# A change to a kernel

A Trainium2 kernel in raw Bass. Each change is traced through the code before it is run; then its result is given, and at the end why.

## The inputs

From the reference program:

~~~python
kernel_name = 'mk_prb_d1_jaxref_r2_8f5741'
~~~

The reference program's inputs, by name, type and shape:

~~~text
L0_attn_x: float32 [2, 4096, 512]
L0_attn_qkv_weight: float32 [1536, 512]
L0_attn_proj_weight: float32 [512, 512]
L0_attn_proj_bias: float32 [512]
L0_ffn_enc_w: float32 [512, 1024]
L0_ffn_enc_b: float32 [1024]
L0_ffn_s2c_w: float32 [1024, 64]
L0_ffn_s2c_b: float32 [64]
L0_ffn_r_w1: float32 [64, 64]
L0_ffn_r_b1: float32 [64]
L0_ffn_r_w2: float32 [64, 8]
L0_ffn_r_b2: float32 [8]
L0_ffn_e_w1: float32 [8, 64, 512]
L0_ffn_e_b1: float32 [8, 512]
L0_ffn_e_w2: float32 [8, 512, 64]
L0_ffn_e_b2: float32 [8, 64]
L0_ffn_c2s_w: float32 [64, 1024]
L0_ffn_c2s_b: float32 [1024]
L0_ffn_dec_w: float32 [1024, 512]
L0_ffn_dec_b: float32 [512]
L0_ffn_ln_g: float32 [512]
L0_ffn_ln_b: float32 [512]
~~~

## The kernel

This version passes the check below. Parts that the changes do not touch are left out, as marked.

~~~python
from contextlib import ExitStack
import concourse.bass as bass
from concourse import mybir
ALU = mybir.AluOpType
ACT = mybir.ActivationFunctionType
AX = mybir.AxisListType
F32 = mybir.dt.float32
F32R = mybir.dt.float32r
I32 = mybir.dt.int32
P = 128
BATCH, SEQ, DIM = 2, 4096, 512
TOK = BATCH * SEQ
BLK = 512
NB = TOK // BLK
NT = BLK // P
TT = TOK // P
KC = DIM // P
HID = 1024
HC = HID // P
MOE = 64
NE = 8
EH = 512
EC = EH // P
NJ = NE * EC
HEADS, HD = 32, 16
HG = P // HD
LN_EPS = 1e-5
DEN_EPS = 1e-15
VW = 2 * P + 2
VROW = 3 * P
NS = 2 * TOK // BLK + NE - 1
E1A, E2, B2, E1B = 0, EH, 2 * EH, 2 * EH + P
EW = 3 * EH + P
BIAS_ROWS = 80
COLUMNS = (("enc_b", HC), ("c2s_b", HC), ("e_b1", NJ), ("r_b1", 1), ("s2c_b", 1), ("r_b2", NE))
COLS = sum(n for _, n in COLUMNS)
SMALL = P + NE + P
KV_ORDER = (14, 15, 8, 9, 10, 11, 12, 13, 0, 1, 2, 3, 4, 5, 6, 7)
def wait(eng, sem, value):
    if value > 0:
        eng.wait_ge(sem, value)
def f32(ap):
    return ap.bitcast(F32)
class Sems(dict):
    def __init__(self, nc, ctx):
        super().__init__()
        self.nc, self.ctx = nc, ctx
    def __missing__(self, name):
        self[name] = self.ctx.enter_context(self.nc.semaphore(name))
        return self[name]
class Memory(dict):
    def __init__(self, nc):
        super().__init__()
        self.nc, self.placed, self.floor = nc, [], (nc.sbuf_base + 31) // 32 * 32
    def put(self, stages, name, shape, dt=F32):
        size = 4
        for n in shape[1:]:
            size *= n
        step = 512 if size >= 512 else 32
        size = (size + 31) // 32 * 32
        taken = sorted((a, b) for a, b, s in self.placed if set(s) & set(stages))
        at = (self.floor + step - 1) // step * step
        for a, b in taken:
            if at + size <= a:
                break
            at = max(at, (b + step - 1) // step * step)
        assert at + size <= self.nc.sbuf_usable_end, (name, at + size)
        self.placed.append((at, at + size, stages))
        self[name] = self.nc.alloc_sbuf_tensor_at(name, list(shape), dt, offset=at)
        return at
    def split(self, stages, name, shape):
        self.put(stages, name + "_h", shape, F32R)
        at = self.put(stages, name + "_l", shape, F32R)
        self[name + "_raw"] = self.nc.alloc_sbuf_tensor_at(name + "_raw", list(shape), F32, offset=at)
def pass3(pe, out, w_hi, w_lo, x_hi, x_lo, start, stop):
# ... lines 76 to 81 stand in the diff
    put("ABCcD", "ident", [P, P])
    put("ABCcD", "cols", [P, COLS])
    put("ABCcD", "ones", [P, 2], F32R)
    put("ABCcD", "half_down", [P, NT])
    put("ABCcD", "eps", [P, NT])
    put("ABCcD", "eps4", [P, NT])
    put("ABCcD", "held", [P, NT])
    for n in ("st", "mv"):
        put("ABCcD", n, [P, NT, 6 if n == "st" else 2])
    put("ABCcD", "ve", [P, NT])
    put("ABCcD", "rs", [P, NT])
    for n in ("w1", "w2"):
        put("BCcD", n, [P, TT])
    for n in ("idx1", "idx2"):
        put("BCcD", n, [P, TT], I32)
    put("BCc", "eidx", [P, NS], I32)
    split("CcD", "dec", [P, HC, DIM])
    split("CcD", "wq", [P, KC, DIM])
    put("CcD", "c2s", [P, HID], F32R)
    put("CcD", "ln_g", [P, DIM])
    put("CcD", "bias", [P, DIM])
    for s in range(BATCH):
        stages = "BCcD" if s else "CcD"
        for n in ("mh", "ml"):
            put(stages, f"{n}{s}", [P, KC, DIM], F32R)
        put(stages, f"ks{s}", [P, DIM])
    split("A", "enc", [P, KC, HID])
    put("A", "s2c", [P, HC, P], F32R)
    put("A", "s2c_raw", [P, HC, P])
    for i in range(2):
        put("AB", f"xs{i}", [P, 2, KC, BLK], F32R)
    split("AB", "wk", [P, KC, DIM])
    split("AB", "wv", [P, KC, DIM])
    put("AB", "ctok", [P, TT, P])
    put("AB", "lg", [P, TT, NE])
    for i in range(2):
        put("A", f"x{i}", [P, NT, DIM])
    put("A", "sp_t", [P, 2, BLK])
    put("A", "sph", [P, 3, BLK], F32R)
    put("A", "spl", [P, 3, BLK], F32R)
    for n in ("cont", "rh"):
        put("A", n, [P, BLK])
        put("A", n + "h", [P, BLK], F32R)
# ... lines 125 to 133 left out
    for i in range(2):
        put("A", f"e1_raw{i}", [P, EH])
        put("A", f"e2_raw{i}", [P, EC, MOE])
# ... lines 137 to 150 left out
    put("B", "picked", [P, TT, NE], F32R)
    for i in range(2):
        put("B", f"sc{i}", [P, TT + 32, NE])
    for n in ("m1", "m2", "s1", "s2"):
        put("B", n, [P, TT])
    put("AB", "w8", [P, NE])
    put("AB", "trif", [P, P])
    put("B", "tri", [P, P], F32R)
    put("AB", "tri8", [P, NE, NE])
    put("AB", "j512", [P, BLK // 32])
    put("AB", "g512", [P, NS])
    put("B", "cmp", [P, NE, BLK // 32])
    put("B", "nt", [P, NE])
    put("B", "prod", [P, NE, NE])
    put("B", "base", [P, NE])
    put("B", "late", [P, NS, NE])
    put("B", "lates", [P, NS])
    put("BCc", "wt0", [P, EW], F32R)
    put("BCc", "gt0", [P, NT, P])
    put("BCc", "cl", [P, 2, BLK], F32R)
    for i in range(3):
        put("Cc", f"wt{i + 1}", [P, EW], F32R)
        put("Cc", f"yo{i}", [P, NT, MOE])
    for i in range(1, 3):
        put("Cc", f"gt{i}", [P, NT, P])
    put("Cc", "ch", [P, 2, BLK], F32R)
    put("Cc", "hidh", [P, 4, BLK], F32R)
    put("Cc", "hidl", [P, 4, BLK], F32R)
    put("Cc", "eo", [P, 2, BLK])
    put("c", "c2s_raw", [P, HID])
    put("Cc", "bias2", [P, 2, DIM])
    put("cD", "xsd", [P, 2, KC, BLK], F32R)
    put("D", "rate", [P, 2, BLK])
    put("D", "rateh", [P, 3, BLK], F32R)
    put("D", "ratel", [P, 3, BLK], F32R)
    put("D", "q", [P, 2, DIM])
    put("D", "qk", [P, HEADS, HD + 1])
    put("D", "qn", [P, 2, DIM])
    put("D", "qnh", [P, NT, KC, P], F32R)
    put("D", "qnl", [P, NT, KC, P], F32R)
    for i in range(3):
        put("D", f"xd{i}", [P, NT, DIM])
    for i in range(2):
        put("D", f"out{i}", [P, NT, DIM])
    for n in ("ga", "gb"):
        put("D", n, [P, 2, NT, MOE])
    put("D", "half", [P, NT, MOE])
    put("D", "mo", [P, NT, 2, MOE])
# ... lines 199 to 208 left out
def key_value(pe, T, S, bank, xs, t, name):
    o = slice(t * P, (t + 1) * P)
    for c in range(KC):
        pe.matmul(bank[:, :], xs[:, 0, c, o], T[f"w{name}_h"][:, c, :], start=(c == 0), stop=False)
        pe.matmul(bank[:, :], xs[:, 0, c, o], T[f"w{name}_l"][:, c, :], start=False, stop=False)
        k = pe.matmul(bank[:, :], xs[:, 1, c, o], T[f"w{name}_h"][:, c, :], start=False, stop=(c == KC - 1))
    k.then_inc(S[f"{name}_done"], 1)
def front(nc, d, T, S, both):
    with ExitStack() as ctx:
        psum = [ctx.enter_context(nc.psum_tensor("A_" + n, [P, 512], F32)) for n in
                ("T0", "T1", "S", "R", "C", "L")]
        bE, bT, (bS, bR, bC, bL) = both, psum[0:2], psum[2:6]
        x, xs = [T["x0"], T["x1"]], [T["xs0"], T["xs1"]]
# ... lines 222 to 231 left out
        def _(sp):
# ... lines 233 to 237 left out
            def load_expert(e):
# ... lines 239 to 241 left out
                sp.dma_start(T[f"e2_raw{e % 2}"][:, :, :], d["e_w2"][:, e * EC * MOE:(e + 1) * EC * MOE]
                             .rearrange("p (j n) -> p j n", n=MOE)).then_inc(S[f"e_in{e % 2}"], 16)
            def store_expert(e):
# ... lines 245 to 248 left out
                sp.dma_start(ew[0:MOE, E1B:E1B + EH], f32(es[0:MOE, 0:EH])).then_inc(S[f"es_stored{e % 2}"], 16)
                sp.dma_start(ew[:, E2:B2 + 2], f32(es[:, EH:2 * EH + 2])).then_inc(S[f"es_stored{e % 2}"], 16)
                sp.dma_start(ew[MOE + 2:P, E1B:E1B + EH], T["zt"][MOE + 2:P, :]).then_inc(S["rows_stored"], 16)
                for r, b1 in enumerate((T["b1h"], T["b1l"])):
                    sp.dma_start(ew[MOE + r, E1B:E1B + EH].rearrange("(j n) -> j n", n=P),
# ... lines 254 to 261 left out
            for i in range(NB):
# ... lines 263 to 265 left out
                sp.dma_start(d["xs"][i], f32(xs[i % 2][:, :, :, :])).then_inc(S[f"xs_stored{i % 2}"], 16)
# ... lines 267 to 270 left out
                if i == 2:
                    sp.wait_ge(S["consts"], CONSTS)
                    sp.dma_start(d["slots"].rearrange("(p a b) c -> p a (b c)", p=P, b=NT),
                                 T["zt"][:, :].unsqueeze(1).broadcast_to([P, NS, BLK])).then_inc(S["rows_stored"], 16)
# ... lines 275 to 286 left out
        def _(pool):
# ... lines 288 to 317 left out
            pool.iota(T["g512"][:, :], pattern=[[BLK, NS]], base=0, channel_multiplier=0,
# ... lines 319 to 322 left out
        def _(act):
            def turn(i, c):
# ... lines 325 to 328 left out
                act.activation(xs[i % 2][:, 0, c, :], bT[c % 2][:, :], ACT.Copy).then_inc(S["xh_out"], 1)
# ... lines 330 to 348 left out
            def router(i):
                act.wait_ge(S["rt1_done"], i + 1)
                wait(act, S["rhl_out"], i)
                act.activation(T["rh"][:, :], bR[:, :], ACT.Relu, bias=T["r_b1"]).then_inc(S["rh_out"], 1)
                act.wait_ge(S["ctok_out"], i + 1)
                act.activation(T["ctok"][:, i * NT:(i + 1) * NT, MOE:P], T["ctok"][:, i * NT:(i + 1) * NT, 0:MOE],
# ... lines 355 to 360 left out
            act.activation(T["s2c"][:, :, 0:MOE], T["s2c_raw"][:, :, 0:MOE], ACT.Copy).then_inc(S["wh_out"], 1)
            act.wait_ge(S["cols_in"], 16)
            act.wait_ge(S["prepared"], 3)
            for i in range(NB):
                for m in range(HC):
# ... lines 366 to 382 left out
                    if i >= 8 and m == 4:
# ... lines 384 to 388 left out
                        act.activation(es2[:, :, 0:MOE], raw2[:, :, :], ACT.Copy).then_inc(S["esh_out"], 1)
# ... lines 390 to 392 left out
        def _(pe):
            def turn(i, c):
# ... lines 395 to 397 left out
                for t in range(NT):
                    k = pe.transpose(bT[c % 2][:, t * P:(t + 1) * P], x[i % 2][:, t, c * P:(c + 1) * P], ident[:, :])
                k.then_inc(S["turned"], 1)
            def encode(i, m):
                wait(pe, S["sp_out"], i * HC + m - 1)
                s = slice(m * P, (m + 1) * P)
                for c in range(KC):
                    if m == 0:
                        pe.wait_ge(S["xl_out"], i * KC + c + 1)
                        if i == 0:
                            pe.wait_ge(S["wl_out"], c + 1)
                    k = pass3(pe, bE[m % 2][:, :], T["enc_h"][:, c, s], T["enc_l"][:, c, s], xs[i % 2][:, 0, c, :],
                              xs[i % 2][:, 1, c, :], c == 0, c == KC - 1)
# ... lines 411 to 419 left out
            def router(i):
                pe.wait_ge(S["contl_out"], i + 1)
                wait(pe, S["rh_out"], i)
                pass3(pe, bR[:, :], T["r1h"][:, :], T["r1l"][:, :], T["conth"][:, :], T["contl"][:, :], True, True)\
# ... lines 424 to 431 left out
            def logits(i):
# ... lines 433 to 437 left out
                for t in range(NT):
                    s = slice(t * P, (t + 1) * P)
# ... lines 440 to 443 left out
            for i in range(NB):
                for m in range(HC):
                    encode(i, m)
                    if i == 0 and m == 1:
                        pe.wait_ge(S["wl_out"], KC + 1)
# ... lines 449 to 471 left out
            pe.wait_ge(S["wl_out"], KC + 1 + 2 * KC)
            pe.wait_ge(S["sp_out"], NB * HC)
            key_value(pe, T, S, bE[0], xs[0], 0, "k")
            content(NB - 1, HC - 1)
            key_value(pe, T, S, bE[1], xs[0], 0, "v")
# ... lines 477 to 479 left out
        def _(dve):
# ... lines 481 to 494 left out
            def turn(i, c):
                dve.wait_ge(S["xh_out"], i * KC + c + 1)
                dve.tensor_tensor(xs[i % 2][:, 1, c, :], bT[c % 2][:, :], f32(xs[i % 2][:, 0, c, :]), ALU.subtract)\
                    .then_inc(S["xl_out"], 1)
            def weights(n, c, at):
                dve.wait_ge(S["wh_out"], at)
                dve.tensor_tensor(T[n + "_l"][:, c, :], T[n + "_raw"][:, c, :], f32(T[n + "_h"][:, c, :]), ALU.subtract)\
                    .then_inc(S["wl_out"], 1)
# ... lines 503 to 515 left out
            def router(i):
# ... lines 517 to 520 left out
                dve.tensor_tensor(T["rhh"][MOE:P, :], T["rh"][MOE:P, :], f32(T["rhh"][MOE:P, :]), ALU.subtract)\
                    .then_inc(S["rhl_out"], 1)
                dve.wait_ge(S["ctr_done"], i + 1)
                dve.tensor_reduce(T["ctok"][:, i * NT:(i + 1) * NT, 0:MOE],
# ... lines 525 to 547 left out
            dve.tensor_tensor(T["s2c"][:, :, MOE:P], T["s2c_raw"][:, :, 0:MOE], f32(T["s2c"][:, :, 0:MOE]), ALU.subtract)\
                .then_inc(S["wl_out"], 1)
            for i in range(NB):
                for m in range(HC):
# ... lines 552 to 565 left out
                    if i == 0 and m == 2:
                        dve.wait_ge(S["s2c_summed"], 1)
                        dve.scalar_tensor_tensor(out=T["s2c_b"][0:MOE, :], in0=bL[0:MOE, 0:1], scalar=0.5,
                                                 in1=T["s2c_b"][0:MOE, :], op0=ALU.mult, op1=ALU.add)
                        dve.tensor_scalar(T["s2c_b"][MOE:P, :], bL[MOE:P, 0:1], 0.5, None, ALU.mult)\
# ... lines 571 to 603 left out
                    if i >= 8 and m == 5:
# ... lines 605 to 609 left out
                        dve.tensor_tensor(es[MOE:P, 0:EH], raw1[MOE:P, :], f32(es[MOE:P, 0:EH]), ALU.subtract)\
                            .then_inc(S["es_out"], 1)
                        dve.tensor_copy(f32(es[:, 2 * EH:2 * EH + 2]), T["b2t"][:, e:e + 1].broadcast_to([P, 2]))
                        dve.tensor_tensor(es2[:, :, MOE:P], raw2[:, :, :], f32(es2[:, :, 0:MOE]), ALU.subtract)\
# ... lines 614 to 630 left out
def spread_pe(pe, T, S, k, bank):
    pe.wait_ge(S["total_out"], KC * (k + 1))
    for g in range(KC):
        m = pe.transpose(bank[:, g * P:(g + 1) * P], T["total"][:, g, 2 * P:2 * P + 1].broadcast_to([P, P]), T["ident"][:, :])
    m.then_inc(S["ks_done"], 1)
def spread_act(act, T, S, s, k, bank):
    act.wait_ge(S["ks_done"], k + 1)
    act.activation(T[f"ks{s}"][:, :], bank[:, :], ACT.Copy).then_inc(S["ks_out"], 1)
def turn_dve(dve, T, S, k, bank):
    dve.wait_ge(S["vth_out"], k + 1)
    dve.tensor_tensor(T["vtl"][:, :, :], bank[:, :].rearrange("p (g n) -> p g n", g=KC), f32(T["vth"][:, :, :]),
                      ALU.subtract).then_inc(S["vtl_out"], 1)
def project_pe(pe, T, S, k, g, bank):
    pe.wait_ge(S["vtl_out"], k + 1)
    pass3(pe, bank[:, :], T["vth"][:, g, :], T["vtl"][:, g, :], T["wp_h"][:, g, :], T["wp_l"][:, g, :], True, True)\
        .then_inc(S["m_done"], 1)
def project_act(act, T, S, s, k, g, bank):
    act.wait_ge(S["m_done"], k * KC + g + 1)
    act.activation(T[f"mh{s}"][:, g, :], bank[:, :], ACT.Copy).then_inc(S["mh_out"], 1)
def project_dve(dve, T, S, s, k, g, bank):
    dve.wait_ge(S["mh_out"], k * KC + g + 1)
    dve.tensor_tensor(T[f"ml{s}"][:, g, :], bank[:, :], f32(T[f"mh{s}"][:, g, :]), ALU.subtract)\
        .then_inc(S["ml_out"], 1)
def turn_pe(pe, T, S, k, bank):
    pe.wait_ge(S["numm_out"], k + 1)
    for g in range(KC):
        m = pe.transpose(bank[:, g * P:(g + 1) * P], T["numm"][:, g, :], T["ident"][:, :])
    m.then_inc(S["vt_done"], 1)
def turn_act(act, T, S, k, bank):
    act.wait_ge(S["vt_done"], k + 1)
    act.activation(T["vth"][:, :, :], bank[:, :].rearrange("p (g n) -> p g n", g=KC), ACT.Copy)\
        .then_inc(S["vth_out"], 1)
def dispatch_dve(dve, T, S):
# ... lines 664 to 718 left out
    then(dve.tensor_tensor(T["late"][:, :, :], T["g512"][:, :].unsqueeze(2).broadcast_to([P, NS, NE]),
                           T["base"][:, :].unsqueeze(1).broadcast_to([P, NS, NE]), ALU.is_ge))
# ... lines 721 to 742 left out
def keyvalue(nc, d, T, S, both):
    with ExitStack() as ctx:
        psum = [ctx.enter_context(nc.psum_tensor("B_" + n, [P, 512], F32)) for n in
                ("KV2", "A0", "A1", "A2", "A3", "X")]
        bK, bA, bX = both + psum[0:1], psum[1:5], psum[5]
        xs = [T["xs0"], T["xs1"]]
# ... lines 749 to 753 left out
        def _(sp):
            sp.dma_start(T["wp_raw"][:, :, :], d["wqp"][1].rearrange("p (c n) -> p c n", c=KC)).then_inc(S["w_in0"], 16)
            for p in range(2, NB):
                sp.wait_ge(S["v_done"], (p - 2) * NT + NT)
                sp.dma_start(f32(xs[p % 2][:, :, :, :]), d["xs"][KV_ORDER[p]]).then_inc(S[f"xsb_in{p % 2}"], 16)
# ... lines 759 to 797 left out
        def _(act):
# ... lines 799 to 812 left out
            for n in range(TT):
# ... lines 814 to 817 left out
                if n == X_RANK:
                    act.wait_ge(S["count_done"], 1)
                    act.activation(T["pos"][:, :, :], bX[:, :].rearrange("p (t e) -> p t e", e=NE), ACT.Copy)\
                        .then_inc(S["count_out"], 1)
                if n == X_CNT:
                    act.wait_ge(S["count_done"], 2)
                    act.wait_ge(S["b_consts"], 2)
                    act.activation(T["sc0"][:, 32:32 + TT, :], bX[:, :].rearrange("p (t e) -> p t e", e=NE), ACT.Copy)\
# ... lines 826 to 830 left out
                if n == X_TURN:
                    turn_act(act, T, S, 0, bX)
                if X_M <= n < X_M + KC:
                    project_act(act, T, S, 1, 0, n - X_M, bX)
                if n == X_KS:
                    spread_act(act, T, S, 1, 0, bX)
            totals(1)
        @block.tensor
        def _(pe):
            def project(n, name):
# ... lines 841 to 849 left out
                key_value(pe, T, S, bK[use % 3], xs[p % 2], t, name)
            def outer(n):
# ... lines 852 to 857 left out
                for g in range(KC):
                    s = slice(g * P, (g + 1) * P)
# ... lines 860 to 863 left out
            for n in range(TT):
# ... lines 865 to 869 left out
                if n == X_RANK:
                    pe.wait_ge(S["picked_out"], 1)
                    pe.wait_ge(S["tri_out"], 4)
                    pe.matmul(bX[:, :], T["tri"][:, :], T["picked"][:, :, :].rearrange("p t e -> p (t e)"), start=True,
                              stop=True).then_inc(S["count_done"], 1)
                if n == X_CNT:
                    pe.wait_ge(S["count_out"], 1)
                    pe.matmul(bX[:, :], T["ones"][:, 0:1].broadcast_to([P, P]),
                              T["picked"][:, :, :].rearrange("p t e -> p (t e)"), start=True, stop=True)\
                        .then_inc(S["count_done"], 1)
                if n == X_TURN:
                    pe.wait_ge(S["count_out"], 2)
                    turn_pe(pe, T, S, 0, bX)
                if X_M <= n < X_M + KC:
                    wait(pe, S["ml_out"], n - X_M)
                    project_pe(pe, T, S, 0, n - X_M, bX)
                if n == X_KS:
                    pe.wait_ge(S["ml_out"], KC)
                    spread_pe(pe, T, S, 0, bX)
# ... lines 889 to 892 left out
        def _(dve):
# ... lines 894 to 910 left out
            for i in range(2):
                dve.tensor_copy(T["cl"][MOE:P, i, :], f32(T["ones"][MOE:P, 0:1]).broadcast_to([MOE, BLK]))\
                    .then_inc(S["cl_ones"], 1)
            dispatch = dispatch_dve(dve, T, S)
            for n in range(TT):
                key(n)
                if n < RANK_AT or X_CNT < n < CLOSE_AT:
                    next(dispatch, None)
                    next(dispatch, None)
                if n == CLOSE_AT:
                    dve.wait_ge(S["b_consts"], 5)
                    close_products(dve, T, S, 0)
                value(n)
                if n == X_TURN:
                    turn_dve(dve, T, S, 0, bX)
                if 20 <= n < 20 + KC:
                    c = n - 20
                    dve.wait_ge(S["wh_out"], W_WP + c + 1)
                    dve.tensor_tensor(T["wp_l"][:, c, :], T["wp_raw"][:, c, :], f32(T["wp_h"][:, c, :]), ALU.subtract)\
                        .then_inc(S["wl_out"], 1)
                if X_M <= n < X_M + KC:
# ... lines 932 to 942 stand in the diff
        LAST = NS * EC
        M_AT, KS_AT, m_bank = (4, 5, 6, 7), 8, (bO[1], bY, bT, bY)
        DEC = [("dec", c) for c in range(HC)] + [("wq", c) for c in range(KC)]
        block = ctx.enter_context(nc.Block())
        @block.sync
        def _(sp):
            def next_slots(g):
                if g >= 3:
                    sp.wait_ge(S["tin_done"], g - 2)
                load_slots(sp, d, T, S, g)
            def next_expert(g):
                if g >= 4:
                    sp.wait_ge(S["e2_done"], (g - 4) * EC + EC)
                    sp.wait_ge(S["eo_out"], g - 3)
                load_expert(sp, d, T, S, g)
            def store(g):
                sp.wait_ge(S["yo_out"], g + 1)
                sp.dma_start(d["eo"][g * BLK:(g + 1) * BLK, :].rearrange("(p j) c -> p j c", j=NT), yo[g % 3][:, :, :])\
                    .then_inc(S[f"eo_stored{g % 3}"], 16)
            next_slots(1)
            for g in range(1, NS):
                next_expert(g)
                if g + 1 < NS:
                    next_slots(g + 1)
                if g == 2:
                    sp.dma_start(T["dec_raw"][:, :, :], d["dec_w"][:, :].rearrange("p (c n) -> p c n", n=DIM))\
                        .then_inc(S["w_in1"], 16)
                    sp.dma_start(T["wq_raw"][:, :, :], d["wqp"][0].rearrange("p (c n) -> p c n", c=KC))\
                        .then_inc(S["w_in2"], 16)
                    sp.dma_start(T["bias2"][:, :, :], d["bias2"][:, :, :]).then_inc(S["vec_in"], 16)
                    sp.dma_start(T["ln_g"][:, :], d["ln_g"][:, :]).then_inc(S["vec_in"], 16)
                if g == 8:
                    sp.wait_ge(S["ks_out"], BATCH)
                    sp.wait_ge(S["m_done"], BATCH * KC)
                    sp.dma_start(T["c2s_raw"][:, :], d["c2s_w"][:, :]).then_inc(S["w_in3"], 16)
                    sp.dma_start(f32(T["xsd"][:, :, :, :]), d["xs"][0]).then_inc(S["xsd_in"], 16)
                if g >= 6:
# ... lines 980 to 987 stand in the diff
            pool.tensor_tensor(T["bias"][:, :], T["bias2"][:, 0, :], T["bias2"][:, 1, :], ALU.add)
        @block.scalar
        def _(act):
            def matrix(n):
                if n == 2:
                    turn_act(act, T, S, 1, bY)
                if n in M_AT:
                    g = M_AT.index(n)
                    project_act(act, T, S, 0, 1, g, m_bank[g])
                if n == KS_AT:
                    spread_act(act, T, S, 0, 1, bY)
            def content(g):
                act.wait_ge(S["tin_done"], g + 1)
                if g >= 2:
                    act.wait_ge(S["e1_done"], (g - 2) * EC + EC)
                act.activation(ch[:, g % 2, :], bT[:, :], ACT.Copy).then_inc(S["ch_out"], 1)
            def close(g):
                act.wait_ge(S["e2_done"], g * EC + EC)
                wait(act, S["tout_done"], g - 1)
                act.activation(eo[:, g % 2, :], bO[g % 2][:, :], ACT.Identity, bias=f32(wt[g % 4][:, B2:B2 + 1]))\
                    .then_inc(S["eo_out"], 1)
            content(0)
            for n in range(LAST + LAG):
                g, j = divmod(n, EC)
                if j == 0 and g + 1 < NS:
                    content(g + 1)
                if j == 2 and 1 <= g <= NS:
                    close(g - 1)
                if n < LAST:
                    act.wait_ge(S["e1_done"], n + 1)
                    wait(act, S["e2_done"], n - 3)
                    act.activation(hidh[:, n % 4, :], bH[n % 4][:, :], ACT.Relu).then_inc(S["hidh_out"], 1)
# ... lines 1020 to 1028 left out
        def _(pe):
            def matrix(n):
                if n == 2:
                    turn_pe(pe, T, S, 1, bY)
# ... lines 1033 to 1039 left out
                if n == KS_AT:
                    pe.wait_ge(S["ml_out"], BATCH * KC)
                    spread_pe(pe, T, S, 1, bY)
            def turn_in(g):
# ... lines 1044 to 1047 left out
                for t in range(NT):
                    k = pe.transpose(bT[:, t * P:(t + 1) * P],
                                     gt[g % 3][:, t, :], T["ident"][:, :])
                k.then_inc(S["tin_done"], 1)
            def turn_out(g):
# ... lines 1053 to 1056 left out
                for t in range(NT):
                    k = pe.transpose(bY[:, t * P:(t + 1) * P], eo[:, g % 2, t * P:(t + 1) * P], T["ident"][:, :])
                k.then_inc(S["tout_done"], 1)
            def first(n):
# ... lines 1061 to 1069 left out
                o = slice(E1A + j * P, E1A + (j + 1) * P)
                b = slice(E1B + j * P, E1B + (j + 1) * P)
                pe.matmul(bH[n % 4][:, :], w[:, o], ch[:, g % 2, :], start=True, stop=False)
                pe.matmul(bH[n % 4][:, :], w[:, b], cl[:, g % 2, :], start=False, stop=True).then_inc(S["e1_done"], 1)
            def second(n):
                g, j = divmod(n, EC)
                o = slice(E2 + j * P, E2 + (j + 1) * P)
                pe.wait_ge(S["hidl_out"], n + 1)
                if j == 0:
                    wait(pe, S["eo_out"], g - 1)
                    if g == 1:
                        pe.wait_ge(S["ml_out"], KC + 1)
                pe.matmul(bO[g % 2][:, :], wt[g % 4][:, o], hidh[:, n % 4, :], start=(j == 0), stop=False)
                pe.matmul(bO[g % 2][:, :], wt[g % 4][:, o], hidl[:, n % 4, :], start=False, stop=(j == EC - 1))\
                    .then_inc(S["e2_done"], 1)
            turn_in(0)
            for n in range(LAST + LAG):
                g, j = divmod(n, EC)
                if n >= LAG:
                    second(n - LAG)
                if n < LAST:
                    first(n)
                matrix(n)
                if j == 0 and g + 1 < NS:
# ... lines 1094 to 1099 stand in the diff
        def _(dve):
            def matrix(n):
                if n == 2:
                    turn_dve(dve, T, S, 1, bY)
                if n in M_AT:
                    g = M_AT.index(n)
                    project_dve(dve, T, S, 0, 1, g, m_bank[g])
            def content(g):
                dve.wait_ge(S["ch_out"], g + 1)
                if g >= 2:
                    dve.wait_ge(S["e1_done"], (g - 2) * EC + EC)
                dve.tensor_tensor(cl[0:MOE, g % 2, :], bT[0:MOE, :], f32(ch[0:MOE, g % 2, :]), ALU.subtract)\
                    .then_inc(S["cl_out"], 1)
            def close_tile(g):
                dve.wait_ge(S["tout_done"], g + 1)
                wait(dve, S[f"eo_stored{g % 3}"], 16 * (g // 3))
                dve.tensor_reduce(yo[g % 3][:, :, :], bY[:, :].rearrange("p (t h c) -> p t c h", t=NT, h=2), AX.X, ALU.add)\
                    .then_inc(S["yo_out"], 1)
            content(0)
            close_products(dve, T, S, 1)
            for n in range(LAST + LAG):
                g, j = divmod(n, EC)
                if j == 0 and g + 1 < NS:
                    content(g + 1)
                if n < LAST:
                    dve.wait_ge(S["hidh_out"], n + 1)
                    wait(dve, S["e2_done"], n - 3)
                    dve.scalar_tensor_tensor(out=hidl[:, n % 4, :], in0=bH[n % 4][:, :], scalar=0.0,
                                             in1=f32(hidh[:, n % 4, :]), op0=ALU.max, op1=ALU.subtract)\
                        .then_inc(S["hidl_out"], 1)
                matrix(n)
                if j == 1 and g >= 2:
                    close_tile(g - 2)
                if j == 3 and 2 <= g < 2 + len(DEC):
                    name, c = DEC[g - 2]
                    dve.wait_ge(S["wh_out"], W_DEC + g - 1)
                    dve.tensor_tensor(T[name + "_l"][:, c, :], T[name + "_raw"][:, c, :], f32(T[name + "_h"][:, c, :]),
                                      ALU.subtract).then_inc(S["wl_out"], 1)
                if j == 3 and g == 16:
                    dve.wait_ge(S["wh_out"], W_C2S + 1)
                    dve.tensor_tensor(T["c2s"][MOE:P, :], T["c2s_raw"][MOE:P, :], f32(T["c2s"][MOE:P, :]), ALU.subtract)\
# ... lines 1141 to 1151 stand in the diff
        ga, gb, half, mo, midh, midl = (T[n] for n in ("ga", "gb", "half", "mo", "midh", "midl"))
        heads = [P, HEADS, HD]
        def stages(i):
            return 0 <= i < NB, i + 1 < NB, 1 <= i
        block = ctx.enter_context(nc.Block())
        @block.sync
        def _(sp):
            def load_xs(i):
                sp.wait_ge(S["q_done"], i * NT)
                sp.dma_start(f32(xs[:, :, :, :]), d["xs"][i]).then_inc(S["xsd_in"], 16)
            def load_x(i):
                wait(sp, S["added"], (i - 2) * NT)
                sp.dma_start(x[i % 3][:, :, :], d["x"][i * NT:(i + 1) * NT, :, :].rearrange("t p c -> p t c"))\
                    .then_inc(S[f"xd_in{i % 3}"], 16)
            def store(i, t):
                sp.wait_ge(S["added"], i * NT + t + 1)
                sp.dma_start(out_dram[i * NT + t], out[i % 2][:, t, :]).then_inc(S[f"stored{i % 2}"], 16)
            sp.dma_start(out[0][:, 1, :], d["dec_b"][:, :]).then_inc(S["vec_in"], 16)
            load_x(0)
# ... lines 1171 to 1183 left out
        def _(pool):
# ... lines 1185 to 1188 left out
                pool.wait_ge(S["ve_out"], NB + i + 1)
                pool.tensor_tensor(T["rs"][:, :], T["ve"][:, :], T["half_down"][:, :], ALU.pow).then_inc(S["rs_out"], 1)
            def scale_tile(t):
                o = slice(t, t + 1)
                pool.wait_ge(S["mv_out"], (2 * NB - 1) * NT + t + 1)
                if t == 0:
                    pool.wait_ge(S["added"], (NB - 1) * NT)
                pool.tensor_tensor(T["ve"][:, o], T["mv"][:, t, 1:2], T["eps4"][:, o], ALU.add).then_inc(S["ve_out"], 1)
                pool.wait_ge(S["ve_out"], 2 * NB + t)
                pool.tensor_tensor(T["rs"][:, o], T["ve"][:, o], T["half_down"][:, o], ALU.pow).then_inc(S["rs_out"], 1)
            def gather(i, k):
                t, second = divmod(k, 2)
                n = i * NT + t
                if k == 0:
                    wait(pool, S["mo_out"], (i - 1) * NT)
                pool.indirect_dma_start((gb if second else ga)[:, i % 2, t, :], None, d["eo"][:, :],
                                        bass.IndirectOffsetOnAxis(ap=T["idx2" if second else "idx1"][:, n:n + 1], axis=0))\
                    .then_inc(S[f"g_in{i % 2}"], 16)
            def residual(i, t):
# ... lines 1208 to 1218 stand in the diff
                has_dec, has_att, has_norm = stages(i)
                for s in range(NT + 1):
                    if has_att and s:
                        pool.wait_ge(S["q_out"], (i + 1) * NT + s)
                        residual(i + 1, s - 1)
                    if has_att and s < NT:
                        pool.wait_ge(S["ratel_out"], i * HC + s + 2)
                        gather(i + 1, 2 * s)
                        gather(i + 1, 2 * s + 1)
                    if s == 1 and has_norm:
                        scale(i - 1)
            for t in range(NT):
                scale_tile(t)
        @block.scalar
        def _(act):
            def query(i, t):
                n = i * NT + t
                act.wait_ge(S["q_done"], n + 1)
                wait(act, S["qn_out"], n - 1)
                act.activation(q[:, n % 2, :], bX[t % 2][:, :], ACT.Relu).then_inc(S["q_out"], 1)
            def turned(i, t):
# ... lines 1240 to 1242 left out
                act.activation(qnh[:, t, :, :], bR[:, :].rearrange("p (g n) -> p g n", g=KC), ACT.Copy)\
                    .then_inc(S["qnh_out"], 1)
            def middle(i):
                act.wait_ge(S["mid_done"], i + 1)
                wait(act, S["c2s_done"], i * HC)
                act.activation(midh[:, :], bY[:, :], ACT.Copy).then_inc(S["midh_out"], 1)
            def rates(i, k):
# ... lines 1250 to 1252 left out
                act.activation(rate[:, k % 2, :], bY[:, :], ACT.Tanh, bias=T["c2s_b"][:, k:k + 1], scale=0.5)\
# ... lines 1254 to 1263 left out
                act.activation(out[i % 2][:, t, :], out[i % 2][:, t, :], ACT.Tanh, scale=0.25).then_inc(S["dec_out"], 1)
            for i in range(-1, NB):
                has_dec, has_att, has_norm = stages(i)
                for s in range(HC):
                    if has_att:
                        if 1 <= s <= NT:
                            query(i + 1, s - 1)
                        if 2 <= s <= NT + 1:
                            turned(i + 1, s - 2)
                    if has_dec and s + 1 < HC:
                        rates(i, s + 1)
                    if has_att and s == HC - 2:
                        middle(i + 1)
                    if has_att and s == HC - 1:
                        rates(i + 1, 0)
                if has_dec:
                    for t in range(NT):
                        decoded(i, t)
        @block.tensor
# ... lines 1283 to 1300 stand in the diff
                wait(pe, S["qnl_out"], n)
                for g in range(KC):
                    k = pe.transpose(bR[:, g * P:(g + 1) * P], qn[:, n % 2, g * P:(g + 1) * P], T["ident"][:, :])
                k.then_inc(S["turn_done"], 1)
            def attend(i, t):
                n = i * NT + t
                mh, ml = (T[f"{v}{i * BLK // SEQ}"] for v in ("mh", "ml"))
                if t >= 2:
                    pe.wait_ge(S["res_out"], n - 1)
                else:
                    pe.wait_ge(S["prod_out"], i * NT + t + 3)
                pe.wait_ge(S["qnl_out"], n + 1)
                for g in range(KC):
                    pe.matmul(bX[t % 2][:, :], qnh[:, t, g, :], mh[:, g, :], start=(g == 0), stop=False)
                    pe.matmul(bX[t % 2][:, :], qnh[:, t, g, :], ml[:, g, :], start=False, stop=False)
                    k = pe.matmul(bX[t % 2][:, :], qnl[:, t, g, :], mh[:, g, :], start=False, stop=(g == KC - 1))
                k.then_inc(S["y_done"], 1)
            def middle(i):
                pe.wait_ge(S["mo_out"], i * NT + NT)
                wait(pe, S["rate_out"], i * HC)
                for t in range(NT):
                    k = pe.transpose(bY[:, t * P:(t + 1) * P], mo[:, t, :, :].rearrange("p h c -> p (h c)"),
                                     T["ident"][:, :])
                k.then_inc(S["mid_done"], 1)
            def rates(i, k):
# ... lines 1326 to 1328 left out
                s = slice(k * P, (k + 1) * P)
                pe.matmul(bY[:, :], T["c2s"][:, s], midh[:, :], start=True, stop=False)
                pe.matmul(bY[:, :], T["c2s"][:, s], midl[:, :], start=False, stop=True).then_inc(S["c2s_done"], 1)
            def decoder_sum():
                one = T["ones"][:, 0:1].broadcast_to([P, P])
                for c in range(HC):
                    pe.matmul(bD[0][:, :], one, T["dec_h"][:, c, :], start=(c == 0), stop=False)
                    k = pe.matmul(bD[0][:, :], one, T["dec_l"][:, c, :], start=False, stop=(c == HC - 1))
                k.then_inc(S["dec_summed"], 1)
            def decoder(i, k, tiles=range(NT)):
                n = i * HC + k
                pe.wait_ge(S["ratel_out"], n + 1)
                for t in tiles:
                    o = slice(t * P, (t + 1) * P)
# ... lines 1343 to 1347 left out
                    pe.matmul(bD[t][:, :], rateh[:, n % 3, o], T["dec_h"][:, k, :], start=(k == 0), stop=False)
                    pe.matmul(bD[t][:, :], rateh[:, n % 3, o], T["dec_l"][:, k, :], start=False, stop=False)
                    m = pe.matmul(bD[t][:, :], ratel[:, n % 3, o], T["dec_h"][:, k, :], start=False, stop=(k == HC - 1))
# ... lines 1351 to 1354 left out
            for i in range(-1, NB - 1):
                has_dec, has_att, has_norm = stages(i)
                for s in range(HC):
                    if has_dec:
# ... lines 1359 to 1362 left out
                    if has_dec:
# ... lines 1364 to 1394 left out
        def _(dve):
            def mixture(i):
# ... lines 1397 to 1402 left out
                for t in range(NT):
                    n = i * NT + t
                    wide = [P, 2, MOE]
                    dve.wait_ge(S["half_out"], n + 1)
                    dve.scalar_tensor_tensor(out=mo[:, t, :, :], in0=gb[:, i % 2, t, :].unsqueeze(1).broadcast_to(wide),
                                             scalar=T["w2"][:, n:n + 1],
                                             in1=half[:, t, :].unsqueeze(1).broadcast_to(wide),
                                             op0=ALU.mult, op1=ALU.add).then_inc(S["mo_out"], 1)
            def products(i, t):
                n = i * NT + t
                dve.wait_ge(S["q_out"], n + 1)
                dve.scalar_tensor_tensor(out=qk[:, :, 0:HD], in0=bX[t % 2][:, :].rearrange("p (h d) -> p h d", d=HD),
# ... lines 1415 to 1421 left out
            def share(i, t):
# ... lines 1423 to 1425 left out
                dve.tensor_tensor(qn[:, n % 2, :].rearrange("p (h d) -> p h d", d=HD),
                                  q[:, n % 2, :].rearrange("p (h d) -> p h d", d=HD),
                                  T["rc"][:, :].unsqueeze(2).broadcast_to(heads), ALU.mult).then_inc(S["qn_out"], 1)
            def turned(i, t):
                n = i * NT + t
                dve.wait_ge(S["qnh_out"], n + 1)
                dve.tensor_tensor(qnl[:, t, :, :], bR[:, :].rearrange("p (g n) -> p g n", g=KC), f32(qnh[:, t, :, :]),
                                  ALU.subtract).then_inc(S["qnl_out"], 1)
            def residual(i, t):
# ... lines 1435 to 1437 left out
                dve.tensor_tensor(x[i % 3][:, t, :], bX[t % 2][:, :], x[i % 3][:, t, :], ALU.add)\
                    .then_inc(S["res_out"], 1)
            def middle(i):
                dve.wait_ge(S["midh_out"], i + 1)
                dve.tensor_tensor(midl[:, :], bY[:, :], f32(midh[:, :]), ALU.subtract).then_inc(S["midl_out"], 1)
# ... lines 1443 to 1447 left out
            def decoded(i, t):
                dve.wait_ge(S["dec_done"], i * NT + t + 1)
                wait(dve, S[f"stored{i % 2}"], 16 * NT * (i // 2))
                dve.tensor_tensor(out[i % 2][:, t, :], bD[t][:, :], T["dec_row"][:, :], ALU.add).then_inc(S["biased"], 1)
# ... lines 1452 to 1474 left out
                                         in1=x[i % 3][:, t, :], op0=ALU.mult, op1=ALU.add).then_inc(S["added"], 1)
            def decoder_sum():
                dve.wait_ge(S["dec_summed"], 1)
                dve.wait_ge(S["vec_in"], 48)
                dve.scalar_tensor_tensor(out=T["dec_row"][:, :], in0=out[0][:, 1, :], scalar=2.0, in1=bD[0][:, :],
                                         op0=ALU.mult, op1=ALU.add).then_inc(S["row_out"], 1)
            dve.memset(qk[:, :, HD:HD + 1], DEN_EPS)
            for i in range(-1, NB):
                has_dec, has_att, has_norm = stages(i)
                for s in range(HC):
                    if has_att:
                        if s == 0 and i >= 0:
                            residual(i, NT - 1)
                        if 1 <= s <= NT:
                            products(i + 1, s - 1)
                        if 2 <= s <= NT + 1:
                            turned(i + 1, s - 2)
                        if 1 <= s <= NT:
# ... lines 1493 to 1499 stand in the diff
                    if has_dec and s + 1 < HC:
                        rates(i, s + 1)
                    if has_norm:
                        if s == 0:
                            stats(i - 1, 0)
                            stats(i - 1, 1)
                        if s == 1:
                            stats(i - 1, 2)
                            stats(i - 1, 3)
                        if 3 <= s <= 6:
                            norm(i - 1, s - 3)
                    if has_att and s == HC - 2:
                        middle(i + 1)
                    if has_att and s == HC - 1:
                        rates(i + 1, 0)
                    if has_norm and s >= HC - 2:
                        add(i - 1, 2 * s - 12)
                        add(i - 1, 2 * s - 11)
                    if not has_dec and s == NT:
                        decoder_sum()
                if has_att and has_dec:
# ... lines 1521 to 1528 left out
                    add(last, 0)
                gather_stats(t)
                if 1 <= t < NT - 1:
                    decoded(last, t + 1)
                norm(last, t)
                if t == 2:
                    add(last, 1)
                    add(last, 2)
            add(last, 3)
def build(nc, d, out_dram):
    d = dict(d)
    d["xs"] = nc.dram_tensor("xs_scratch", [NB, P, 2, KC, BLK], F32).ap()
    d["ew"] = nc.dram_tensor("ew_scratch", [NE, P, EW], F32).ap()
    d["slots"] = nc.dram_tensor("slots_scratch", [NS * BLK, P], F32).ap()
    d["eo"] = nc.dram_tensor("eo_scratch", [NS * BLK, MOE], F32).ap()
    with ExitStack() as ctx:
        S = Sems(nc, ctx)
        T = place(nc)
        with ExitStack() as banks:
# ... lines 1548 to 1555 stand in the diff
    from concourse.bass_utils import run_bass_kernel_spmd
    a = {k.removeprefix("L0_ffn_").removeprefix("L0_attn_"): np.asarray(v) for k, v in inputs.items()}
    def chunked(m):
        c = m.shape[0] // P
        return m.reshape(c, P, -1).transpose(1, 0, 2).reshape(P, -1)
    def every(v):
        return np.broadcast_to(v.reshape(1, -1), (P, v.size))
    def twice(m):
        return np.concatenate([m, m], axis=0)
    qkv_t = a["qkv_weight"].T
    vectors = {
        "enc_b": a["enc_b"].reshape(HC, P).T,
        "c2s_b": a["c2s_b"].reshape(HC, P).T,
        "e_b1": a["e_b1"].reshape(NJ, P).T,
        "r_b1": twice(a["r_b1"].reshape(MOE, 1)),
        "s2c_b": twice(a["s2c_b"].reshape(MOE, 1)),
        "r_b2": every(a["r_b2"]),
    }
    host = {
        "x": a["x"].reshape(TOK // P, P, DIM),
        "enc_w": chunked(a["enc_w"]),
        "s2c_w": np.concatenate([chunked(a["s2c_w"]).reshape(P, HC, MOE)] * 2, axis=2).reshape(P, HC * P),
        "e_w1": twice(a["e_w1"].transpose(1, 0, 2).reshape(MOE, NE * EH)),
        "e_w2": chunked(a["e_w2"].reshape(NE * EH, MOE)),
# ... lines 1580 to 1600 left out
~~~

## The check

Each version is built for the chip and then run in the instruction-level simulator with its race detector on. The run must end, and the outputs must be finite and agree with the reference within bounds. A version can fail by a data race, a semaphore race, a deadlock, NaN or inf, wrong values, a read of memory that it has not written, or a refusal by the build. The simulator fills memory that was never written with NaN and refuses most reads of bytes that still belong to an earlier tile. The race detector takes semaphore waits and drains, with what follows from them, as order. Queue order serves between TensorE's matmuls and transposes, except in the row-tile case below; on another engine it does not order a compute instruction's write after an earlier compute instruction's read, whatever the distance. It also counts as data races, when nothing orders them, two engines on one PSUM bank and 32-partition quadrant, reads included; two matmuls from different row tiles of one tiling mode into one bank and quadrant; and two Pool instructions in which different Q7 cores both read or both write the same 16 partitions, the cores being counted from each operand's start partition. A wait on an engine's compute instruction covers its earlier compute instructions. Most reads of SBUF or PSUM bytes last written under another tensor's name are refused, padding included.

## Change 1, to the kernel above

~~~diff
--- before.py
+++ after.py
@@ -76,6 +76,14 @@
     pe.matmul(out, w_hi, x_hi, start=start, stop=False)
     pe.matmul(out, w_lo, x_hi, start=False, stop=False)
     return pe.matmul(out, w_hi, x_lo, start=False, stop=stop)
+def query_tile(pe, T, S, bank, t):
+    o = slice(t * P, (t + 1) * P)
+    xs = T["xsd"]
+    for c in range(KC):
+        pe.matmul(bank[:, :], xs[:, 0, c, o], T["wq_h"][:, c, :], start=(c == 0), stop=False)
+        pe.matmul(bank[:, :], xs[:, 0, c, o], T["wq_l"][:, c, :], start=False, stop=False)
+        k = pe.matmul(bank[:, :], xs[:, 1, c, o], T["wq_h"][:, c, :], start=False, stop=(c == KC - 1))
+    k.then_inc(S["q_done"], 1)
 def place(nc):
     m = Memory(nc)
     put, split = m.put, m.split
@@ -932,11 +940,11 @@
                     project_dve(dve, T, S, 1, 0, n - X_M, bX)
 LAG = 3
 W_C2S = W_DEC + HC + KC
-def experts(nc, d, T, S):
+def experts(nc, d, T, S, shared):
     with ExitStack() as ctx:
         psum = [ctx.enter_context(nc.psum_tensor("C_" + n, [P, 512], F32)) for n in
-                ("H0", "H1", "H2", "H3", "O0", "O1", "T", "Y")]
-        bH, bO, bT, bY = psum[0:4], psum[4:6], psum[6], psum[7]
+                ("H1", "H2", "H3", "O0", "O1", "T", "Y")]
+        bH, bO, bT, bY = [shared] + psum[0:3], psum[3:5], psum[5], psum[6]
         wt = [T[f"wt{i}"] for i in range(4)]
         gt, yo = ([T[f"{n}{i}"] for i in range(3)] for n in ("gt", "yo"))
         ch, cl, hidh, hidl, eo = T["ch"], T["cl"], T["hidh"], T["hidl"], T["eo"]
@@ -980,8 +988,6 @@
                     store(g - 6)
             for g in range(NS - 6, NS):
                 store(g)
-            for k in range(3):
-                sp.wait_ge(S[f"eo_stored{k}"], 16 * NS // 3)
         @block.gpsimd
         def _(pool):
             pool.wait_ge(S["vec_in"], 32)
@@ -1094,6 +1100,9 @@
                     turn_in(g + 1)
                 if j == 1 and g >= 2:
                     turn_out(g - 2)
+            pe.wait_ge(S["wl_out"], W_C2S + 1)
+            pe.wait_ge(S["xsd_in"], 16)
+            query_tile(pe, T, S, shared, 0)
             for g in range((LAST + LAG - 2) // EC - 1, NS):
                 turn_out(g)
         @block.vector
@@ -1141,11 +1150,11 @@
                         .then_inc(S["wl_out"], 1)
             for g in range((LAST + LAG - 2) // EC - 1, NS):
                 close_tile(g)
-def decode(nc, d, T, S, out_dram):
+def decode(nc, d, T, S, out_dram, shared):
     with ExitStack() as ctx:
         psum = [ctx.enter_context(nc.psum_tensor("D_" + n, [P, 512], F32)) for n in
-                ("D0", "D1", "D2", "D3", "X0", "X1", "Y", "R")]
-        bD, bX, bY, bR = psum[0:4], psum[4:6], psum[6], psum[7]
+                ("D0", "D1", "D2", "D3", "X1", "Y", "R")]
+        bD, bX, bY, bR = psum[0:4], [shared, psum[4]], psum[5], psum[6]
         xs, rate, rateh, ratel = (T[n] for n in ("xsd", "rate", "rateh", "ratel"))
         q, qk, qn, qnh, qnl = (T[n] for n in ("q", "qk", "qn", "qnh", "qnl"))
         x, out = [T[f"xd{i}"] for i in range(3)], [T[f"out{i}"] for i in range(2)]
@@ -1208,11 +1217,13 @@
                 if t == 0:
                     pool.wait_ge(S[f"xd_in{i % 3}"], 16 * (i // 3) + 16)
                 pool.tensor_tensor(x[i % 3][:, t, :], x[i % 3][:, t, :], T["bias"][:, :], ALU.add).then_inc(S["xb_out"], 1)
+            for k in range(3):
+                pool.wait_ge(S[f"eo_stored{k}"], 16 * NS // 3)
             for k in range(2 * NT):
                 if k >= NT and k % 2 == 0:
                     pool.wait_ge(S["qn_out"], k // 2 - 1)
                 gather(0, k)
-            pool.wait_ge(S["qn_out"], NT)
+            pool.wait_ge(S["mo_out"], NT)
             for t in range(NT):
                 residual(0, t)
             for i in range(NB):
@@ -1283,18 +1294,15 @@
         def _(pe):
             def query(i, t):
                 n = i * NT + t
+                if n == 0:
+                    return
                 if t == 0:
                     pe.wait_ge(S["xsd_in"], 16 * i + 16)
                 if t >= 2:
                     pe.wait_ge(S["prod_out"], n - 1)
                 else:
                     wait(pe, S["res_out"], (i - 1) * NT + t + 3)
-                o = slice(t * P, (t + 1) * P)
-                for c in range(KC):
-                    pe.matmul(bX[t % 2][:, :], xs[:, 0, c, o], T["wq_h"][:, c, :], start=(c == 0), stop=False)
-                    pe.matmul(bX[t % 2][:, :], xs[:, 0, c, o], T["wq_l"][:, c, :], start=False, stop=False)
-                    k = pe.matmul(bX[t % 2][:, :], xs[:, 1, c, o], T["wq_h"][:, c, :], start=False, stop=(c == KC - 1))
-                k.then_inc(S["q_done"], 1)
+                query_tile(pe, T, S, bX[t % 2], t)
             def turn(i, t):
                 n = i * NT + t
                 pe.wait_ge(S["qn_out"], n + 1)
@@ -1493,7 +1501,7 @@
                             share(i + 1, s - 1)
                         if s > NT:
                             residual(i + 1, s - NT - 1)
-                        if s == HC - 3:
+                        if s == (HC - 3 if has_dec else NT):
                             mixture(i + 1)
                     elif s == 0:
                         residual(i, NT - 1)
@@ -1548,8 +1556,9 @@
             both = [banks.enter_context(nc.psum_tensor(n, [P, 512], F32)) for n in ("AB_E0", "AB_E1")]
             front(nc, d, T, S, both)
             keyvalue(nc, d, T, S, both)
-        experts(nc, d, T, S)
-        decode(nc, d, T, S, out_dram)
+        with nc.psum_tensor("CD_X0", [P, 512], F32) as shared:
+            experts(nc, d, T, S, shared)
+            decode(nc, d, T, S, out_dram, shared)
 def kernel(**inputs):
     import numpy as np
     import concourse.bacc as bacc
~~~

### Trace

1. Hunks in order.
- New `query_tile`: 12 matmuls from `xsd` and `wq_h/_l` into a given bank, `q_done` +1.
- `experts`: takes `shared` as `bH[0]` and allocates 7 banks.
- Three SP waits on `eo_stored{k}` at the end of `experts` are removed.
- PE in `experts`: waits `wl_out` >= W_C2S+1 and `xsd_in` >= 16, then `query_tile(..., shared, 0)`.
- `decode`: `shared` becomes `bX[0]`, 7 banks.
- Pool in `decode`: the `eo_stored` waits now stand before the first gathers; the wait before `residual(0, t)` changes from `qn_out` to `mo_out` >= NT.
- PE `query`: returns at n == 0, else calls `query_tile`.
- DVE: `mixture(0)` moves from s = 5 to s = 4 when `has_dec` is false.
- `build`: `CD_X0` encloses both stages.

2. Bank count. `AB_E0/E1` are closed before `CD_X0` opens. 1 + 7 = 8 banks of 2 KiB in each stage, which fits. The name of the shared bank stays the same across stages, so a read in `decode` meets bytes written under `CD_X0`.

3. Does the early query overwrite H0 while it is being read? NS = 2*8192/512 + 7 = 39, LAST = 156, and the last n with n % 4 == 0 is 152. The loop runs to n = 158, where `second(155)` waits `hidl_out` >= 156. DVE's `hidl` for 152 followed its `hidh_out` wait, so both readers of H0 are finished. The first matmul has start=True, and all of these are full row tiles. Closed by `pe.wait_ge(S["hidl_out"], n + 1)`.

4. Inputs of the query. `xsd` has stages "cD"; SP loads it at g == 8 and adds 16 to `xsd_in`. `wq_l` is written at g - 2 in 8..11, before the c2s subtraction at g == 16. `wl_out`: front gives KC+1+2*KC = 13, wp gives 4 (17), DEC 12 (29), c2s 1 (30). W_C2S + 1 = W_DEC + 13, which is 30 if W_DEC = 17; that constant is not printed. The matching `wh_out` series (`W_WP + c + 1`, then `W_DEC + g - 1`) has the same spacing, and nothing contradicts 17. The wait can be met without any instruction behind it.

5. Does skipping n == 0 upset counts? `q_done` reaches 1 in `experts`. In `decode`, ACT waits n + 1 = 1, and the next tiles add 2, 3, 4. The `load_xs(1)` wait for 4 still covers all readers of `xsd`. Query (0,1) still waits `xsd_in` only through the earlier PE wait of 16. Closed.

6. DVE order for i = -1. At s = 4: `products(0,3)`, `turned`, `share(0,3)`, `mixture(0)`. `residual(0,0)` comes at s = 5. Pool waits `mo_out` >= 4 before `residual(0, t)`. Mixture needs gathers, which Pool issues after `qn_out` >= 1, 2, 3 for tiles 2 and 3 (k = 4, 6 give 1, 2). No printed line of the mixture needs `xb_out`, so no cycle is seen there; the opening lines of `mixture` are left out.

7. The removed waits. They held SP until all 13 stores per buffer had landed: 16*39//3 = 208. Two things depended on them: gathers of `d["eo"]`, and reuse of the `yo` bytes. The gathers are covered by the moved Pool waits. Is the reuse of `yo` covered? `close_tile(g)` waits only for 16*(g//3), so the stores of g = 36, 37, 38 are unwaited in `experts`. They read `yo0`, `yo1`, `yo2`.

8. Placement. `yo{i}` has stages "Cc"; buffers of stage "D" may take the same bytes. Let Z be the end of `ks1`, the lowest free address above the printed persistent buffers. For large AB buffers, `enc`, `s2c` (A) and `xs0/xs1` fill most of the 75776 bytes below `mh1`: 40960 + 32768 = 73728. `wk_h` (8192) does not fit in the remainder and goes to Z; `wk`, `wv`, `ctok` then take Z..Z+65536. BCc buffers such as `wt0` must lie beyond those. Stage Cc does not conflict with AB, so `wt1` lands at Z.

9. Cc offsets from Z: EW = 1664, so a wt is 6656 B. `wt1` 0-6656, `yo0` 6656-7680, `wt2` 7680-14336, `yo1` 14336-15360, `wt3` 15360-22016, `yo2` 22016-23040. All starts are multiples of 512.

10. D offsets from Z. `xsd` ("cD") conflicts with Cc buffers and goes higher. `rate` 4096 B: 0-4096. `rateh` 6144 B: 4096-10240. `ratel`: 10240-16384. `q` 4096 B: 16384-20480. `qk` = 32*17*4 = 2176 B: 20480-22656. So `qk` overlaps `yo2` in 22016-22656, `rateh` overlaps `yo0`, `ratel` overlaps `yo1`. Left-out puts could shift this only if a C or D buffer not live in A or B stood among them; even then D buffers generally refill the Cc area.

11. First writer of those bytes. DVE starts `decode` with `dve.memset(qk[:, :, HD:HD + 1], DEN_EPS)`, writing 4 bytes at 20480 + 64 + 68h. h = 22 gives 22040, inside `yo2`, and h up to 31 stays inside. No wait stands before it. The DMA of `store(38)`, 38 % 3 = 2, reads `yo2`; SP only issues it and leaves the block.

12. Could the block boundary order it? Engines meeting there means SP has issued the DMA. The Trainium skill puts DMA completion in its semaphore reaching the full count, with about 2 µs of fixed cost; an issued transfer is not a finished one. The only remaining wait for `eo_stored2` = 208 is on Pool, inside the new block, unordered with DVE's memset. The race stays open.

13. Other early writers: `load_x(0)` and the `dec_b` load on SP also write D buffers without that wait, but by the sizes they lie past `yo2`. ACT's first write of `rateh` comes much later, after middle and mixture, which follow Pool's gathers and so its waits.

14. Weighing. Bank sharing, counters and the moved mixture hold. The fault is the memset of `qk` over `yo2` bytes that the last expert-output store still reads. It is met at the very start of `decode`, before any output is wrong. The forecast is a data race in SBUF; a remaining doubt is the unprinted placement lines and whether block exit waits for DMAs.

Verdict before the run: it fails with a data race (chance of passing: 17 in 100).

### Result

The version read memory that it had not written, or went out of bounds.

~~~text
RuntimeError: Attempt to read data for sbuf tensor yo2_164 (id: 121) accessed memory that's potentially conflicting with
  - qk_178 (line 69, 
~~~

## Trying a fix

Step 11 found it: the refused read of `yo2_164` is `store(38)`, and `qk_178` is DVE's opening memset over its bytes. The message is cut after "(line 69, ". DVE must wait for the stores; a wait there holds whatever the left-out placements are.

~~~diff
--- before.py
+++ after.py
@@ -1487,4 +1487,6 @@
                 dve.scalar_tensor_tensor(out=T["dec_row"][:, :], in0=out[0][:, 1, :], scalar=2.0, in1=bD[0][:, :],
                                          op0=ALU.mult, op1=ALU.add).then_inc(S["row_out"], 1)
+            for k in range(3):
+                dve.wait_ge(S[f"eo_stored{k}"], 16 * NS // 3)
             dve.memset(qk[:, :, HD:HD + 1], DEN_EPS)
             for i in range(-1, NB):
~~~

Each buffer gets 13 stores, so 208 is reached from DMAs issued before `decode`, and no cycle can arise. The memset and every later DVE write then follow the reads of `yo0` to `yo2`. SP's early loads into `xd0` and `out0` stay unguarded, but their sizes likely put them beyond `yo2`. The earlier `mixture(0)` rests on left-out lines and could still show a second fault. Chance of passing: 86 in 100.

The patched version passed the check.

The run confirms that DVE's waits order the memset after the last read of `yo2`; the patched version was not run on a chip. By the trace's offsets, which rest partly on left-out `put` lines, the memset needs only `eo_stored2`; the other two waits add order, and DVE's opening overlap with the stores is given up. "DVE must wait" is too strong, since a separate placement would also do. "Holds whatever the left-out placements are" is false for ACT's first write of `q`, which no wait on the stores guards; it rests on the placement.

## Why change 1 failed

The rule that decides the case is the check's refusal of a read of bytes last written under another tensor's name. In the kernel before the change, SP's three waits inside the `experts` block protected these bytes. A chip would be exposed too (not run): the Trainium skill's DMA page makes the full semaphore count the proof that a DMA is done, so `DEN_EPS` could land in the stored expert rows.

The trace in hindsight. Steps 7 to 12 reached the exact pair; step 14 forecast the wrong kind of failure. It called the fault "a data race in SBUF" without asking which check meets it first. `store(38)` starts only after the last `close_tile`, and HWDGE needs about 0.6 µs to its first byte, while the memset opens DVE's next block. The write can therefore land first, and the refused read shows that it did.

Step 13 leaves out ACT's first write in `decode`, that of `q`, which waits only for `q_done` >= 1. By the offsets of steps 9 and 10, `q` (16384-20480) lies in the bytes of `wt3` and meets no `yo` buffer.

Step 6 lists `qn_out` waits of 1, 2, 3 for the gathers. `k // 2 - 1` at k = 4 and 6 gives only 1 and 2. The moved `mixture(0)` and the shared bank ran through in the patched version.

To carry over. When a change removes a wait on a store's semaphore or moves it to another engine, work out which later tensors are placed over the store's source and find each engine's first write to them. Each such write by a compute instruction or by another queue's DMA must be ordered after the store's completion. If one is not and lands before the DMA reads, under another tensor's name, the check refuses the read; if it lands later, the missing order is still a race.
